# A change to a kernel

A Trainium2 kernel in raw Bass. Each change is traced through the code before it is run; then its result is given, and at the end why.

## The inputs

From the reference program:

~~~python
kernel_name = 'mk_gnn_resnorm_d2_gnn_r64_81f383'
~~~

The reference program's inputs, by name, type and shape:

~~~text
x: float32 [50000, 128]
src: int32 [12500]
dst: int32 [12500]
edge_type_3: int32 [12500]
node_type_3: int32 [50000]
L0_gnn_W0: float32 [128, 128]
L0_gnn_a_src0: float32 [4, 32]
L0_gnn_a_dst0: float32 [4, 32]
L0_gnn_b0: float32 [128]
L0_gnn_W1: float32 [128, 128]
L0_gnn_a_src1: float32 [4, 32]
L0_gnn_a_dst1: float32 [4, 32]
L0_gnn_b1: float32 [128]
L0_gnn_W2: float32 [128, 128]
L0_gnn_a_src2: float32 [4, 32]
L0_gnn_a_dst2: float32 [4, 32]
L0_gnn_b2: float32 [128]
L0_gnn_ln0_g: float32 [128]
L0_gnn_ln0_b: float32 [128]
L0_gnn_ln1_g: float32 [128]
L0_gnn_ln1_b: float32 [128]
L1_gnn_W_e: float32 [3, 128, 128]
L1_gnn_b_e: float32 [3, 128]
L1_gnn_W_n: float32 [3, 128, 512]
L1_gnn_b_n: float32 [3, 128]
~~~

## The kernel

This version passes the check below. Parts that the changes do not touch are left out, as marked.

~~~python
from contextlib import ExitStack
import concourse.bass as bass
from concourse import mybir
ALU = mybir.AluOpType
ACT = mybir.ActivationFunctionType
AX_X = mybir.AxisListType.X
F32 = mybir.dt.float32
I32 = mybir.dt.int32
BF16 = mybir.dt.bfloat16
P = 128
EPS = 1e-5
NEG_SLOPE = 0.2
BIG = 1.0e30
SKIP = 1000000
class Steps:
    def __init__(self, eng, sem):
        self.eng, self.sem, self.base, self.c, self.i, self.per = eng, sem, 0, 0, 0, 0
        self.due = eng.alloc_register("due")
    def enter(self, i, per):
        self.i, self.per, self.c = i, per, 0
    def loop(self, bodies, per):
        self.base, self.c = self.base + self.c, 0
        def leave():
            self.base, self.i, self.per, self.c = self.base + bodies * per, 0, 0, 0
        return leave
    def wait(self, sem, value, first=None):
        if first and not isinstance(value, int):
            self.eng.reg_mov(self.due, value)
            value = self.due
            self.eng.wait_ge(*first)
        self.eng.wait_ge(sem, value)
    def mark(self, ins):
        ins.then_inc(self.sem, 1)
        self.c += 1
        return self.base + self.i * self.per + self.c
    def until(self, mark, first=None):
        self.wait(self.sem, mark, first)
    def did(self, ins, first=None):
        ins.then_inc(self.sem, 1)
        self.c += 1
        self.wait(self.sem, self.base + self.i * self.per + self.c, first)
def run(eng, body, lo, hi, peel=()):
    i = lo
    while i < hi:
        if i in peel:
            body(i)
            i += 1
            continue
        end = min([x for x in peel if x > i] + [hi])
        end = min(end, hi)
        if end - i == 1:
            body(i)
        else:
            with eng.Fori(i, end) as r:
                body(r)
        i = end
def build(nc, a, out):
# ... lines 58 to 60 left out
    A_S = [a[f"L0_gnn_a_src{l}"] for l in range(3)]
# ... lines 62 to 65 left out
    N, D = x.shape
    E = src.shape[0]
    H, C = A_S[0].shape
    K3 = WE.shape[0]
    assert D == P and H * C == P and K3 == 3
    G, Q = 4, 4
    R = G * Q
    SB = P * R
    NS = -(-N // SB)
    LAST = NS - 1
    T = -(-E // P)
    CH = 7
    assert T % (2 * CH) == 0
    IT = T // (2 * CH)
    TU = 2 * CH
    FULL = E // T
    TAIL = E - FULL * T
    assert FULL == P - 1 and 0 < TAIL < T
# ... lines 84 to 95 stand in the diff
    table = [nc.dram_tensor(f"target_rows_{l}", (T * P, D), F32).ap() for l in range(4)]
    src0 = nc.dram_tensor("source_x_rows", (T * P, D), F32).ap()
    hdd = nc.dram_tensor("target_h_rows", (T * P, D), F32).ap()
# ... lines 99 to 101 left out
    def sblocks(ap):
        return ap[0:LAST * SB, :].rearrange("(i p r) d -> i p (r d)", p=P, r=R)
    def tail_block(ap):
        return ap[N - SB:N, :].rearrange("(p r) d -> p (r d)", r=R)
    with ExitStack() as ctx:
        def sb(name, shape, dt=F32):
            return ctx.enter_context(nc.sbuf_tensor(name, shape, dt))
        def sem(name):
            return ctx.enter_context(nc.semaphore(name))
# ... lines 111 to 114 left out
        bank = ctx.enter_context(nc.psum_tensor("bank", [P, 8, 512], F32))
# ... lines 116 to 137 left out
        e_s = sb("e_s", [P, H, T])
        e_f = sb("e_f", [P, H, T])
        fm = sb("fm", [P, H, T])
        mp = sb("mp", [P, H, T + 1])
        ea = sb("ea", [P, H, T])
        es = sb("es", [P, H, T])
        ep = sb("ep", [P, H, T])
        sm = sb("sm", [P, 6, H])
        smr = sb("smr", [H, 2, P])
        smo = sb("smo", [H, P + 1])
        smb = smr[:, 0, :]
        ci = sb("ci", [P, H])
# ... lines 150 to 160 left out
        negns = sb("negns", [P, T])
        negseen = sb("negseen", [P, T])
        unlast = sb("unlast", [P, T])
        last_r = sb("last_r", [P, T])
        more_r = sb("more_r", [P, T])
        none_r = sb("none_r", [P, T])
        keep = sb("keep", [P, T])
# ... lines 168 to 172 left out
        zero = sb("zero", [P, T])
# ... lines 174 to 177 left out
        ident = sb("ident", [P, P])
# ... lines 179 to 232 left out
        d_sel = sem("d_selected")
# ... lines 234 to 241 left out
        q_ev = sem("q_source_h_out")
        q_ea = sem("q_target_h_out")
        q_st = [sem(f"q_h_stored_{h}") for h in range(2)]
        m_dve = sem("m_dve")
# ... lines 246 to 251 stand in the diff
        r_pe = sem("r_pe")
        s_scan = sem("scan_pieces_done")
        f_sq = sem("f_squares_ready")
# ... lines 255 to 295 left out
        def _(sp):
# ... lines 297 to 319 left out
            sp.dma_start(types[:, 0:LAST * R].rearrange("p (i r) -> p i r", r=R),
                         ntype[0:LAST * SB].rearrange("(i p r) -> p i r", p=P, r=R)).then_inc(s_nt, 16)
# ... lines 322 to 326 left out
            def dense(i, beside=None):
                for slot in range(SLOTS):
                    if beside:
                        beside(slot)
                    if slot == Q - 1 and (not isinstance(i, int) or i < LAST):
                        nxt = tail_block(x) if isinstance(i, int) and i + 1 == LAST else sblocks(x)[i + 1, :, :]
                        sp.wait_ge(d_t, 4 * Q * i + Q)
                        sp.dma_start(dx[:, :, :].rearrange("p r d -> p (r d)"), nxt).then_inc(d_ld, 16)
                dest = tail_block(out) if isinstance(i, int) and i == LAST else sblocks(out)[i, :, :]
                for q in range(Q):
                    sp.wait_ge(d_o, Q * i + q + 1)
                    sp.dma_start(dest[:, q * G * D:(q + 1) * G * D],
                                 dy[:, q * G:(q + 1) * G, :].rearrange("p r d -> p (r d)")).then_inc(d_st, 16)
# ... lines 340 to 344 left out
            def p1(l):
                n0 = l * T
                def body(i):
                    for h in range(2):
# ... lines 349 to 351 left out
                        sp.wait_ge(q_ea, n0 + i * TU + (h + 1) * CH)
# ... lines 353 to 357 left out
                for h in range(2):
                    sp.wait_ge(q_ea, n0 + (IT - 1) * TU + (h + 1) * CH)
                    sp.dma_start(chunks(hdd)[2 * (IT - 1) + h, :, :], stage(st3, h)).then_inc(q_st[h], 16)
            def load_h(l, c):
                if c >= 2:
                    sp.wait_ge(p3, l * NM + c - 1)
                sp.dma_start(stage(std_, c % 2), chunks(hdd)[c, :, :]).then_inc(l_h[c % 2], 16)
            def messages(l, slot):
                for c in pieces(slot, NM - 2):
                    load_h(l, c + 2)
# ... lines 368 to 370 left out
            def finish(l, slot):
                for c in pieces(slot, NM):
                    if l == 2 and c >= 2:
                        sp.wait_ge(f_v, l * NM + c - 1)
                        sp.wait_ge(f_sq, l * NM + c - 1)
                        load_x(c)
                    if c >= 2:
                        store_rows(l, c - 2)
            def store_rows(l, c):
                sp.wait_ge(f_out, l * NM + c + 1)
# ... lines 381 to 390 left out
            def typed_targets():
# ... lines 392 to 402 left out
                run(sp, body, 0, IT - 1)
                for h in range(2):
                    store(2 * (IT - 1) + h, h)
            def last_rows():
# ... lines 407 to 413 left out
                run(sp, body, 0, IT - 1)
            run(sp, dense, 0, PRE, (LAST - 1, LAST))
            for l in range(3):
                i = first[l]
                sp.wait_ge(s_g, 16 * T * (l + 1))
                if l == 0:
                    sp.wait_ge(s_sv, 16 * 2 * IT)
                p1(l)
                for h in range(2):
# ... lines 423 to 442 stand in the diff
            sp.wait_ge(s_out, 16 * T)
        @block.gpsimd
        def _(pool):
            pool.memset(ident[:, :], 0.0).then_inc(s_id, 1)
            pool.wait_ge(s_id, 1)
            pool.affine_select(out=ident[:, :], in_=ident[:, :], compare_op=ALU.not_equal, fill=1.0,
                               base=0, pattern=[[-1, P]], channel_multiplier=1).then_inc(s_id, 1)
            for n, (part, value) in enumerate(((dst_i[96:P, :, :], SKIP), (src_i[96:P, :], 0),
                                               (et_i[96:P, :], K3), (dst_i[0:1, 1, 0:1], -1))):
                pool.wait_ge(s_id, n + 2)
                pool.memset(part, value).then_inc(s_id, 1)
# ... lines 454 to 506 left out
            for l in range(1, 4):
                for c in range(NM + 1):
                    if l == 3 and c < NM:
                        h, r = c % 2, rows[:, c * CH:(c + 1) * CH, :]
                        if c == 0:
                            pool.wait_ge(p3, 3 * NM)
                        pool.wait_ge(l_x[h], 32 * (c // 2 + 1))
                        pool.tensor_tensor(r, r, st3[:, h * CH:(h + 1) * CH, :], ALU.add).then_inc(f_x, 1)
                    if c:
                        pool.wait_ge(f_y, (l - 1) * NM + c)
# ... lines 517 to 522 left out
                pool.wait_ge(f_src, l * NM)
# ... lines 524 to 527 left out
            pool.wait_ge(d_st, 16 * Q * NS)
# ... lines 529 to 536 left out
        def _(pe):
            pe.wait_ge(s_w, 16 * 23)
            pe.wait_ge(s_id, 2)
            for l in range(3):
                if l:
                    pe.wait_ge(s_pd, 1 + 2 * l)
                pe.transpose(bank[:, 0, 0:P], wraw[:, l, :], ident[:, :]).then_inc(s_ppe, 1)
                pe.wait_ge(s_pd, 2 + 2 * l)
                pe.matmul(bank[:, 1, 0:2 * H], wtr, amat[:, :], start=True, stop=True).then_inc(s_ppe, 1)
            for j in range(4):
                for n in range(3):
                    pe.transpose(bank[:, 2 + j, n * D:(n + 1) * D], wnraw[:, n, j * D:(j + 1) * D], ident[:, :])
            for n in range(3):
                last = pe.transpose(bank[:, 6, n * D:(n + 1) * D], weraw[:, n, :], ident[:, :])
            last.then_inc(s_ppe, 1)
            pe.wait_ge(s_ready, 1)
            pe.wait_ge(s_b3, 48)
            def bias(dest, off, n, times, stop=True):
                src_ = bias3[:, off:off + n]
# ... lines 556 to 562 stand in the diff
                    buf = dxh if s else dx
                    for j in range(G):
                        last = pe.transpose(bank[:, q, j * D:(j + 1) * D], buf[:, q * G + j, :], ident[:, :])
# ... lines 566 to 577 left out
                def project(q):
                    pe.wait_ge(d_xt, i * 16 + 12 + q + 1)
                    for hh in range(2):
                        if not isinstance(i, int) or i * 8 + q * 2 + hh >= 2:
                            pe.wait_ge(d_sel, i * 8 + q * 2 + hh - 1)
# ... lines 583 to 588 left out
                for u in range(4 * Q + 1):
                    if u < 4 * Q:
                        turn(*divmod(u, Q))
                    if u:
                        s, q = divmod(u - 1, Q)
                        if s < 3:
# ... lines 595 to 600 stand in the diff
                def turn(i, tt):
                    n, h = n0 + i * TU + tt, tt // CH
                    if tt % CH == 0:
# ... lines 604 to 607 left out
                    pe.transpose(bank[:, tt % 2, 0:D], stg[:, tt, :], ident[:, :])
                    pe.transpose(bank[:, tt % 2, D:2 * D], std_[:, tt, :], ident[:, :]).then_inc(q_t, 1)
                def body(i):
                    turn(i, 0)
                    for tt in range(TU):
# ... lines 613 to 616 left out
                        if not isinstance(n, int) or n >= 2:
                            pe.wait_ge(q_ev, n - 1)
                            pe.wait_ge(q_ea, n - 1)
                        for k in range(2):
                            o = bank[:, 2 + 2 * k + tt % 2, 0:WA]
                            bias(o, BO[l], WA, 1)
                            last = pe.matmul(o, xt2[:, tt % 2, k * D:(k + 1) * D], wall[:, l, :],
# ... lines 624 to 637 stand in the diff
                pe.transpose(bank[:, 6, P:2 * P], rowa[:, 1, :], ident[:, :]).then_inc(r_pe, 1)
                pe.wait_ge(r_dve, 2 * l + 2)
                pe.transpose(bank[:, 7, 0:P], rowo[:, 0:P], ident[:, :]).then_inc(r_pe, 1)
            def typed_messages():
                def turn(i, tt):
# ... lines 643 to 647 left out
                    pe.transpose(bank[:, tt % 2, 0:D], stg[:, tt, :], ident[:, :]).then_inc(v_t, 1)
                def apply(i, tt):
# ... lines 650 to 653 left out
                    for k in range(3):
                        o = bank[:, 2 + tt % 2, k * D:(k + 1) * D]
                        pe.matmul(o, bias3[:, BEO + k * D:BEO + (k + 1) * D], ones3[:, :], start=True, stop=True)
                        pe.matmul(o, etm[:, k, tt:tt + 1].broadcast_to((P, D)), identb[:, :],
# ... lines 658 to 670 left out
                def body(i):
                    turn(i, 0)
                    pe.wait_ge(v_et, i + 1)
                    for tt in range(TU + 1):
# ... lines 675 to 677 left out
                            apply(i, tt)
                        if tt:
# ... lines 680 to 686 stand in the diff
                        pe.wait_ge(l_u[h], 16 * (i + 1))
                    if not isinstance(n, int) or n >= 2:
                        pe.wait_ge(u_xt, n - 1)
                    pe.transpose(bank[:, tt % 2, 0:D], std_[:, tt, :], ident[:, :]).then_inc(u_t, 1)
# ... lines 691 to 702 left out
                run(pe, body, 0, IT, (0,))
            run(pe, dense, 0, PRE, (0,))
# ... lines 705 to 719 stand in the diff
        def _(act):
            act.wait_ge(s_ready, 1)
# ... lines 722 to 730 left out
            def dense(i, beside=None, more=True):
                def sums(s, q, tile):
                    for j in range(G):
                        last = nc.scalar.activation(junk[:, j, :], tile(j), ACT.Square,
                                                    accum_out=dstd[:, s, q * G + j:q * G + j + 1])
                    last.then_inc(d_ss, 1)
                    act.wait_ge(d_ss, i * 16 + s * 4 + q + 1)
                    nc.scalar.activation(dstd[:, s, q * G:(q + 1) * G], dstd[:, s, q * G:(q + 1) * G], ACT.Sqrt,
                                         scale=1.0 / D, bias=eps[:, 0:1]).then_inc(d_std, 1)
                def type0(q):
                    for hh in range(2):
                        n = i * 8 + q * 2 + hh
                        act.wait_ge(d_p, n + 1)
                        if not isinstance(n, int) or n >= 2:
                            act.wait_ge(d_sel, n - 1)
                        nc.scalar.activation(dsel[:, 2 * hh:2 * hh + 2, :],
                                             bank[:, 4 + 2 * hh:6 + 2 * hh, 0:D], ACT.Copy).then_inc(d_s0, 1)
                def last_sums(q):
                    act.wait_ge(d_sel, i * 8 + q * 2 + 2)
                    sums(3, q, lambda j: dy[:, q * G + j, :])
                for u in range(4 * Q + 1):
                    if 2 <= u < 4 * Q:
                        turn(i, *divmod(u, Q))
                    if u:
                        s, q = divmod(u - 1, Q)
                        if s < 3:
                            act.wait_ge(d_h, i * 12 + s * 4 + q + 1)
                            sums(s, q, lambda j: bank[:, q, j * D:(j + 1) * D])
                        else:
                            type0(q)
                            if q:
                                last_sums(q - 1)
                        if beside:
                            beside(u - 1)
                if more:
                    for q in range(2):
                        turn(i + 1, 0, q)
                last_sums(Q - 1)
            def ahead(i):
                for q in range(2):
                    turn(i, 0, q)
            def p1(l):
# ... lines 773 to 779 left out
                def body(i):
                    turn(i, 0)
                    for tt in range(TU):
# ... lines 783 to 788 left out
                        nc.scalar.activation(st3[:, tt, :], bank[:, 4 + tt % 2, 0:D], ACT.Copy)
                        nc.scalar.activation(ld[:, bass.ds(i * TU + tt, 1), :],
# ... lines 791 to 798 stand in the diff
            def finish(l, slot):
                for c in pieces(slot, NM):
                    if l == 2:
                        if c:
                            squares(l, c - 1)
                            deviations(l, c - 1)
                        means(c)
                    else:
                        if c:
                            deviations(l, c - 1)
                        squares(l, c)
            def finish_last(l):
                if l == 2:
                    squares(l, NM - 1)
                deviations(l, NM - 1)
            def means(c):
                cs = slice(c % NR * CH, (c % NR + 1) * CH)
                act.wait_ge(f_src, 2 * NM + c + 1 - NR)
# ... lines 817 to 824 left out
            def squares(l, c):
                if l == 2:
                    act.wait_ge(f_mean, 2 * c + 2)
                elif l * NM + c >= NR:
                    act.wait_ge(f_src, l * NM + c + 1 - NR)
# ... lines 830 to 835 left out
            def deviations(l, c):
                cs = slice(c % NR * CH, (c % NR + 1) * CH)
                act.wait_ge(f_v, l * NM + c + 1)
                nc.scalar.activation(csm[:, 2, cs], fmv[:, cs, 1:2].rearrange("p t o -> p (t o)"), ACT.Sqrt,
                                     bias=eps[:, 0:1])
                act.wait_ge(f_sq, l * NM + c + 1)
                nc.scalar.activation(csm[:, 3, cs], csm[:, 1, cs], ACT.Sqrt, scale=1.0 / D, bias=eps[:, 0:1])\
                    .then_inc(f_std, 1)
            def typed_messages():
# ... lines 845 to 850 left out
                def message(i, tt):
                    n = i * TU + tt
                    act.wait_ge(v_w, n + 1)
                    if not isinstance(n, int) or n >= 2:
                        act.wait_ge(v_v, n - 1)
                    nc.scalar.activation(em[:, tt % 2, :], bank[:, 2 + tt % 2, 0:3 * D], ACT.Relu).then_inc(v_m, 1)
# ... lines 857 to 872 left out
            def typed_targets():
# ... lines 874 to 892 left out
                run(act, body, 0, IT, (0,))
            def last_rows():
# ... lines 895 to 902 left out
                run(act, body, 0, IT)
            ahead(0)
            run(act, dense, 0, PRE - 1, (0,))
            dense(PRE - 1, more=False)
# ... lines 907 to 927 stand in the diff
        def _(dve):
            v = nc.vector
            st = Steps(dve, d_dve)
            cut = [0]
            DENSE = 32
# ... lines 933 to 935 left out
            v.memset(zero[:, :], 0.0)
            v.memset(types[:, :], SKIP)
            v.memset(smo[:, 0:1], -BIG)
# ... lines 939 to 941 left out
            for h in range(H):
                v.memset(hm[h * C:(h + 1) * C, h:h + 1], 1.0)
# ... lines 944 to 946 left out
            for off, n in cent:
                st.did(v.tensor_reduce(bmean[:, k:k + n], brow[:, off:off + n * D].rearrange("o (n d) -> o n d", n=n),
                                       AX_X, ALU.add))
                st.did(v.tensor_scalar(bmean[:, k:k + n], bmean[:, k:k + n], 1.0 / D, None, ALU.mult))
                w3 = brow[:, off:off + n * D].rearrange("o (n d) -> o n d", n=n)
                st.did(v.tensor_tensor(w3, w3, bc(bmean[:, k:k + n], D), ALU.subtract))
                if n == 1:
                    v.tensor_scalar(brow[:, BO[k] + D + 2 * H:BO[k] + WA], bmean[:, k:k + 1], -1.0, None, ALU.mult)
                k += n
            st.did(v.tensor_copy(bpart[:, 0, :], brow[:, :]))
            st.did(v.tensor_tensor(brest[:, :], brow[:, :], bpart[:, 0, :], ALU.subtract))
            st.did(v.tensor_copy(bpart[:, 1, :], brest[:, :]))
            st.did(v.tensor_tensor(brest[:, :], brest[:, :], bpart[:, 1, :], ALU.subtract))
            v.tensor_copy(bpart[:, 2, :], brest[:, :]).then_inc(s_pd, 1)
            for l in range(3):
# ... lines 962 to 971 left out
                v.tensor_scalar(wcen[:, l, :], wraw[:, l, :], wmean[:, l:l + 1], None, ALU.subtract)
# ... lines 973 to 979 left out
            st.did(v.tensor_reduce(wmean[:, 4:16], w3, AX_X, ALU.add))
            st.did(v.tensor_scalar(wmean[:, 4:16], wmean[:, 4:16], 1.0 / D, None, ALU.mult))
            st.did(v.tensor_tensor(w3, w3, bc(wmean[:, 4:16], D), ALU.subtract))
            v.tensor_copy(wet[:, :], bank[:, 6, 0:3 * D])
            v.tensor_scalar(centre[:, :], ident[:, :], 1.0 / D, None, ALU.subtract)
            st.did(v.tensor_copy(identb[:, :], ident[:, :]))
# ... lines 986 to 992 left out
            v.tensor_scalar(negns[:, :], ns[:, :], -BIG, None, ALU.mult)
            v.tensor_scalar(keep[:, :], ns[:, :], -1.0, 1.0, ALU.mult, ALU.add)
            v.tensor_scalar(unlast[:, :], lastf[:, :], BIG, -BIG, ALU.mult, ALU.add)
            v.tensor_copy(last_r[:, :], lastf[:, ::-1])
            st.did(v.tensor_scalar(more_r[:, :], lastf[:, ::-1], -1.0, 1.0, ALU.mult, ALU.add))
            st.did(v.tensor_tensor_scan(none_r[:, :], more_r[:, :], zero[:, :], 1.0, ALU.mult, ALU.add))
            st.did(v.tensor_scalar(lastf[:, :], lastf[:, :], -float(SKIP), float(SKIP), ALU.mult, ALU.add))
            st.did(v.tensor_tensor(lastf[:, :], lastf[:, :], dst_f[:, 0, :], ALU.add))
            v.tensor_copy(put_i[:, :], lastf[:, :]).then_inc(s_put, 1)
            st.did(v.tensor_tensor_scan(kept[:, :], ns[:, :], ns[:, :], 0.0, ALU.max, ALU.max))
            st.did(v.tensor_scalar(negseen[:, :], kept[:, :], -BIG, None, ALU.mult))
# ... lines 1004 to 1014 stand in the diff
                    dve.wait_ge(d_std, i * 16 + s * 4 + q + 1)
                    st.did(v.reciprocal(drs[:, s, q * G:(q + 1) * G], dstd[:, s, q * G:(q + 1) * G]))
                if not isinstance(i, int) or i:
                    dve.wait_ge(d_st, i * 16 * Q)
                for l in range(3):
                    for q in range(Q):
                        rstd(q, l)
                        v.tensor_tensor(dxh[:, q * G:(q + 1) * G, :],
                                        bank[:, q, :].rearrange("p (g d) -> p g d", g=G),
                                        bc(drs[:, l, q * G:(q + 1) * G], D), ALU.mult).then_inc(d_xh, 1)
                        beside(l * Q + q)
                def recip(q):
                    dve.wait_ge(d_std, i * 16 + 12 + q + 1)
                    return st.mark(v.reciprocal(drs[:, 3, q * G:(q + 1) * G], dstd[:, 3, q * G:(q + 1) * G]))
                def norm(q, mark):
                    st.until(mark)
                    g = slice(q * G, (q + 1) * G)
                    v.tensor_tensor(dy[:, g, :], dy[:, g, :], bc(drs[:, 3, g], D), ALU.mult).then_inc(d_o, 1)
# ... lines 1033 to 1036 left out
                for q in range(Q):
                    for hh in range(2):
# ... lines 1039 to 1042 left out
                        if hh:
                            beside(3 * Q + q)
# ... lines 1045 to 1050 left out
                        st.until(mark)
                        v.scalar_tensor_tensor(out=dy[:, g, :], in0=dxh[:, g, :], scalar=2.0,
                                               in1=dsel[:, 2 * hh:2 * hh + 2, :],
# ... lines 1054 to 1073 stand in the diff
                    for tt in range(TU):
                        n = n0 + i * TU + tt
                        b = bank[:, 2 + tt % 2, :].rearrange("p (o n) -> p o n", o=1)
                        dve.wait_ge(q_h, n + 1)
# ... lines 1078 to 1163 stand in the diff
                dest = msg_f[:, :, ts].rearrange("p (h c) t -> p t h c", h=H)
                v.tensor_tensor(dest, rows[:, ts, :].rearrange("p t (h c) -> p t h c", h=H),
                                heads(e_s, c * CH, CH), ALU.mult)
                dve.wait_ge(l_h[h], 16 * (l * IT + c // 2 + 1))
                st.did(v.tensor_tensor(hs, hs, heads(e_f, c * CH, CH), ALU.mult))
                d2 = msg_f[:, :, ts].rearrange("p f t -> p t f")
                v.tensor_tensor(d2, d2, std_[:, h * CH:(h + 1) * CH, :], ALU.add).then_inc(p3, 1)
            def scan(a_of, c):
                for h in range(H):
                    f = msg_f[:, c + h * C, :]
                    last = v.tensor_tensor_scan(f, a_of(h), f, 0.0, ALU.mult, ALU.add)
                return last
            def carry(l, p_of, after):
                dve.wait_ge(*after)
                for h in range(H):
                    v.tensor_copy(rowa[:, 0, h * C:(h + 1) * C], p_of(h)[:, T - 1:T].broadcast_to((P, C)))
# ... lines 1180 to 1182 left out
                v.tensor_tensor_scan(rowo[:, 1:P + 1], rowt[:, 0, :], rowt[:, 1, :], 0.0, ALU.mult, ALU.add)\
# ... lines 1184 to 1186 left out
            def fix(p_of, c):
                for h in range(H):
                    f = msg_f[:, c + h * C, :]
                    last = v.scalar_tensor_tensor(out=f, in0=p_of(h), scalar=cin[:, bass.ds(c + h * C, 1)],
                                                  in1=f, op0=ALU.mult, op1=ALU.add)
                return last
            def finish(l, c):
                h, cs = c % 2, slice(c % NR * CH, (c % NR + 1) * CH)
                hs = slice(h * CH, (h + 1) * CH)
                if l * NM + c >= NR:
                    dve.wait_ge(f_src, l * NM + c + 1 - NR)
                o = stg[:, hs, :]
                if l * IT + c // 2:
                    dve.wait_ge(f_st[h], 16 * (l * IT + c // 2))
                done = st.mark(v.tensor_tensor(o.rearrange("p t (h c) -> p t h c", h=H),
                                               msg_f[:, :, c * CH:(c + 1) * CH].rearrange("p (h c) t -> p t h c", h=H),
                                               heads(es, c * CH, CH), ALU.mult))
                if l == 2:
                    dve.wait_ge(l_x[h], 32 * (c // 2 + 1))
                    st.until(done)
                    done = st.mark(v.tensor_tensor(o, o, std_[:, hs, :], ALU.add))
                st.until(done)
                for j in range(CH):
                    last = v.bn_stats(fst6[:, j, :], o[:, j, :])
                done = st.mark(last)
                if c:
                    reciprocals(l, c - 1)
                st.until(done)
                for j in range(CH):
                    last = v.bn_aggr(fmv[:, c % NR * CH + j, :], fst6[:, j, :])
                last.then_inc(f_v, 1)
                if c:
                    normalise(l, c - 1)
            def reciprocals(l, c):
                cs = slice(c % NR * CH, (c % NR + 1) * CH)
                dve.wait_ge(f_std, l * NM + c + 1)
                v.reciprocal(csm[:, 4:6, cs], csm[:, 2:4, cs]).then_inc(f_y, 1)
            def normalise(l, c):
                dve.wait_ge(f_y, l * NM + c + 1)
# ... lines 1226 to 1230 left out
            def typed_messages():
# ... lines 1232 to 1241 left out
                def body(i):
                    DP = 1 + TU
# ... lines 1244 to 1254 left out
                leave = st.loop(IT, 1 + TU)
                run(dve, body, 0, IT, (0,))
                leave()
            def typed_targets():
                def chunk(h):
                    hs = slice(h * CH, (h + 1) * CH)
                    v.scalar_tensor_tensor(out=stg[:, hs, :], in0=std_[:, hs, :], scalar=2.0, in1=stg[:, hs, :],
                                           op0=ALU.mult, op1=ALU.add).then_inc(u_y, 1)
                def body(i):
                    DP = 1 + TU
                    st.enter(i, DP)
                    st.did(v.tensor_copy(ntc[:, :, :], ntm[:, :, bass.ds(i * TU, TU)]))
                    for tt in range(TU):
                        n = i * TU + tt
                        st.wait(u_s0, n + 1, met)
                        for k in range(2):
                            ins = v.copy_predicated(stg[:, tt, :], ntc[:, k, tt:tt + 1].broadcast_to((P, D)),
# ... lines 1272 to 1274 left out
                        ins.then_inc(u_sel, 1)
# ... lines 1276 to 1279 left out
                leave = st.loop(IT, 1 + TU)
                run(dve, body, 0, IT, (0,))
                leave()
            def last_rows():
                def chunk(i, h):
# ... lines 1285 to 1287 left out
                    st.did(v.tensor_tensor(o, kept[:, bass.ds(c * CH, CH)].rearrange("p (t o) -> p t o", o=1)
                                           .broadcast_to((P, CH, D)),
                                           cin.rearrange("p (o f) -> p o f", o=1).broadcast_to((P, CH, D)),
                                           ALU.mult))
                    st.did(v.tensor_tensor(o, o, msg_f[:, :, bass.ds(c * CH, CH)].rearrange("p f t -> p t f"),
                                           ALU.add))
                    dve.wait_ge(l_w[h], 16 * (i + 1))
                    v.tensor_tensor(o, o, std_[:, hs, :], ALU.add).then_inc(w_y, 1)
                    dve.wait_ge(w_sq, c + 1)
                    v.tensor_reduce(csm[:, 0, hs], st3[:, hs, :], AX_X, ALU.add).then_inc(w_v, 1)
                    dve.wait_ge(w_std, c + 1)
                    st.did(v.reciprocal(csm[:, 4, hs], csm[:, 0, hs]))
                    v.tensor_tensor(rows[:, bass.ds(c * CH, CH), :], o, bc(csm[:, 4, hs], D), ALU.mult)\
                        .then_inc(u_o, 1)
                def body(i):
                    st.enter(i, 6)
                    for h in range(2):
                        chunk(i, h)
                    assert st.c == 6
                leave = st.loop(IT, 6)
                run(dve, body, 0, IT)
                leave()
            run_dense(0, PRE, (0,))
            a_gat, p_gat = (lambda h: ea[:, h, :]), (lambda h: ep[:, h, :])
            for l in range(3):
                i = first[l]
# ... lines 1314 to 1330 stand in the diff
            st.did(last)
# ... lines 1332 to 1340 stand in the diff
        *(f"L0_gnn_{n}{l}" for l in range(3) for n in ("W", "a_src", "a_dst", "b")),
        "L0_gnn_ln0_g", "L0_gnn_ln0_b", "L0_gnn_ln1_g", "L0_gnn_ln1_b",
        "L1_gnn_W_e", "L1_gnn_b_e", "L1_gnn_W_n", "L1_gnn_b_n"]
# ... lines 1344 to 1359 left out
~~~

## The check

Each version is built for the chip and then run in the instruction-level simulator with its race detector on. The run must end, and the outputs must be finite and agree with the reference within bounds. A version can fail by a data race, a semaphore race, a deadlock, NaN or inf, wrong values, a read of memory that it has not written, or a refusal by the build. The simulator fills memory that was never written with NaN and refuses most reads of bytes that still belong to an earlier tile.

## Change 1, to the kernel above

~~~diff
--- before.py
+++ after.py
@@ -84,12 +84,15 @@
     WA = P + 2 * H + 1
     assert N % (NS * R) == 0 and N // (NS * R) <= P
     MB = [0, 4, 10]
-    PRE, FILL = 5, (3, 3, 0)
+    PRE, FILL = 5, (2, 2, 0)
     NM = 2 * IT
     first = [PRE]
     for l in range(3):
-        first.append(first[l] + 4 + FILL[l])
-    assert first[3] == NS - 2
+        first.append(first[l] + 5 + FILL[l])
+    assert first[3] == NS - 1
+    SOFTMAX = {0: 0, 1: 1, 3: 2, 4: 3, 6: 4, 7: 5, 9: 6, 10: 7}
+    TRIPS = {1: 0, 2: 1, 4: 2, 5: 3, 8: 4, 10: 5}
+    EXPS = 7
     SLOTS = 4 * Q
     def pieces(slot, n):
         return range(n * slot // SLOTS, n * (slot + 1) // SLOTS)
@@ -246,6 +249,7 @@
         m_act = sem("m_act")
         m_pe = sem("m_pe")
         m_log = sem("logit_weights_ready")
+        m_ci = sem("softmax_carries_read")
         p3 = sem("messages_written")
         l_h = [sem(f"target_h_loaded_{h}") for h in range(2)]
         r_dve = sem("r_dve")
@@ -423,20 +427,20 @@
                     sp.wait_ge(q_st[h], (l + 1) * IT * 16)
                 for c in range(2):
                     load_h(l, c)
-                dense(i, lambda slot: messages(l, slot))
-                dense(i + 1)
+                dense(i)
+                dense(i + 1, lambda slot: messages(l, slot))
                 dense(i + 2)
+                dense(i + 3)
                 if l == 2:
                     for c in range(2):
                         load_x(c)
-                dense(i + 3, lambda slot: finish(l, slot))
+                dense(i + 4, lambda slot: finish(l, slot))
                 for c in range(NM - 2, NM):
                     store_rows(l, c)
-                run(sp, dense, i + 4, first[l + 1], (LAST - 1, LAST))
+                run(sp, dense, i + 5, first[l + 1], (LAST - 1, LAST))
             typed_targets()
             sp.wait_ge(s_g, 16 * T * 4)
             typed_messages()
-            dense(NS - 2)
             dense(NS - 1)
             last_rows()
             sp.wait_ge(d_st, 16 * Q * NS)
@@ -556,7 +560,7 @@
                 if times > 1:
                     src_ = src_.rearrange("k (o n) -> k o n", o=1).broadcast_to((3, times, n))
                 return pe.matmul(dest, ones3[:, :], src_, start=True, stop=stop)
-            def dense(i):
+            def dense(i, beside=None):
                 def turn(s, q):
                     if s:
                         pe.wait_ge(d_xh, i * 12 + (s - 1) * 4 + q + 1)
@@ -595,6 +599,8 @@
                             layer(s, q)
                         else:
                             project(q)
+                        if beside:
+                            beside(u - 1)
             def p1(l):
                 n0 = l * T
                 pe.wait_ge(d_sel, 8 * first[l])
@@ -624,14 +630,23 @@
                                              start=False, stop=True, skip_group_check=True)
                         last.then_inc(q_h, 1)
                 run(pe, body, 0, IT, (0,) if l == 0 else ())
-            def logits(l):
-                for n, k in enumerate((2, 0, 1) if l else (0, 1)):
-                    pe.wait_ge(m_dve, MB[l] + 2 * n + 1)
+            def trip(l, n):
+                k, back = ((2, 0, 1)[n // 2], n % 2)
+                if l == 0 and k == 2:
+                    return
+                pe.wait_ge(m_dve, MB[l] + n + (1 if l else -1))
+                if back:
+                    pe.transpose(bank[:, 7, 0:H], smb if k == 2 else smo[:, 0:P], ident[0:H, 0:H]).then_inc(m_pe, 1)
+                else:
                     pe.transpose(bank[0:H, 6, 0:P], sm[:, 2 * k, :], ident[:, :])
                     pe.transpose(bank[0:H, 6, P:2 * P], sm[:, 2 * k + 1, :], ident[:, :]).then_inc(m_pe, 1)
-                    pe.wait_ge(m_dve, MB[l] + 2 * n + 2)
-                    pe.transpose(bank[:, 7, 0:H], smb if k == 2 else smo[:, 0:P], ident[0:H, 0:H])\
-                        .then_inc(m_pe, 1)
+            def softmax(l, slot):
+                if slot == 0:
+                    pe.wait_ge(d_sel, 8 * first[l])
+                if slot in TRIPS:
+                    trip(l, TRIPS[slot])
+                if slot == 11:
+                    pe.wait_ge(m_ci, l + 1)
             def carry(l):
                 pe.wait_ge(r_dve, 2 * l + 1)
                 pe.transpose(bank[:, 6, 0:P], rowa[:, 0, :], ident[:, :])
@@ -680,7 +695,7 @@
                             project(i, tt - 1)
                 run(pe, body, 0, IT, (0,))
             def typed_targets():
-                pe.wait_ge(d_sel, 8 * (NS - 2))
+                pe.wait_ge(d_sel, 8 * (NS - 1))
                 def turn(i, tt):
                     n, h = i * TU + tt, tt // CH
                     if tt % CH == 0:
@@ -705,15 +720,16 @@
             for l in range(3):
                 i = first[l]
                 p1(l)
-                logits(l)
-                dense(i)
+                pe.wait_ge(q_ev, (l + 1) * T)
+                pe.wait_ge(q_ea, (l + 1) * T)
+                dense(i, lambda slot: softmax(l, slot))
                 dense(i + 1)
+                dense(i + 2)
                 carry(l)
-                dense(i + 2)
-                run(pe, dense, i + 3, first[l + 1])
+                dense(i + 3)
+                run(pe, dense, i + 4, first[l + 1])
             typed_targets()
             typed_messages()
-            dense(NS - 2)
             dense(NS - 1)
             carry(3)
         @block.scalar
@@ -791,8 +807,8 @@
                                              bank[:, 4 + tt % 2, D:D + 2 * H].rearrange("p (o n) -> p o n", o=1),
                                              ACT.Copy).then_inc(q_ea, 1)
                 run(act, body, 0, IT, (0,) if l == 0 else ())
-            def logits(l):
-                for k in range(3):
+            def softmax(l, slot):
+                for k in range(3 if slot == EXPS else 0):
                     act.wait_ge(m_log, 3 * l + k + 1)
                     buf = (ea, e_s, e_f)[k]
                     nc.scalar.activation(buf[:, :, :], buf[:, :, :], ACT.Exp).then_inc(m_act, 1)
@@ -907,21 +923,20 @@
             for l in range(3):
                 i, end = first[l], first[l + 1]
                 p1(l)
-                logits(l)
                 ahead(i)
-                dense(i)
-                dense(i + 1, more=False)
-                ahead(i + 2)
-                dense(i + 2)
-                dense(i + 3, lambda slot: finish(l, slot), more=end > i + 4)
+                dense(i, lambda slot: softmax(l, slot))
+                dense(i + 1)
+                dense(i + 2, more=False)
+                ahead(i + 3)
+                dense(i + 3)
+                dense(i + 4, lambda slot: finish(l, slot), more=end > i + 5)
                 finish_last(l)
-                if end > i + 4:
-                    run(act, dense, i + 4, end - 1)
+                if end > i + 5:
+                    run(act, dense, i + 5, end - 1)
                     dense(end - 1, more=False)
             typed_targets()
             typed_messages()
-            ahead(NS - 2)
-            dense(NS - 2)
+            ahead(NS - 1)
             dense(NS - 1, more=False)
             last_rows()
         @block.vector
@@ -1004,11 +1019,10 @@
             st.did(v.tensor_scalar(kept[:, :], kept[:, :], -1.0, 1.0, ALU.mult, ALU.add))
             dve.wait_ge(s_nt, 32)
             met = (s_ms, 2)
-            def dense(i, beside=None, extra=0):
+            def dense(i, beside=None):
                 if not beside:
+                    st.enter(i - cut[0], DENSE)
                     beside = (lambda slot: None)
-                DP = DENSE + extra
-                st.enter(i - cut[0], DP)
                 for k in range(2):
                     v.tensor_scalar(dmk[:, k, :], types[:, bass.ds(i * R, R)], float(k + 1), None, ALU.is_equal)
                 def rstd(q, s):
@@ -1054,20 +1068,16 @@
                                                op0=ALU.mult, op1=ALU.add).then_inc(d_sel, 1)
                 for q in range(Q - 2, Q):
                     norm(q, recip(q))
-                assert st.c == DP, st.c
             def run_dense(lo, hi, peel=()):
                 cut[0] = lo
                 leave = st.loop(hi - lo, DENSE)
                 run(dve, dense, lo, hi, peel)
                 leave()
-            def dense_beside(i, piece, n, extra):
-                cut[0] = i
-                leave = st.loop(1, DENSE + extra)
-                def beside(slot):
+            def beside(piece, n):
+                def at(slot):
                     for c in pieces(slot, n):
                         piece(c)
-                dense(i, beside, extra)
-                leave()
+                return at
             def p1(l):
                 n0 = l * T
                 def body(i):
@@ -1078,86 +1088,99 @@
                         v.tensor_copy(rows[:, bass.ds(i * TU + tt, 1), :], b[:, :, 0:D])
                         v.tensor_copy(ls[:, bass.ds(i * TU + tt, 1), :], b[:, :, D:WA]).then_inc(q_ev, 1)
                 run(dve, body, 0, IT)
-            def logits(l):
+            def softmax(l, slot):
                 def lrelu(dest, a_, b_):
                     st.did(v.tensor_tensor(dest[:, :, :], a_, b_, ALU.add))
                     st.did(v.scalar_tensor_tensor(out=dest[:, :, :], in0=dest[:, :, :], scalar=NEG_SLOPE,
                                                   in1=dest[:, :, :], op0=ALU.mult, op1=ALU.max))
+                def summary(k, product, value):
+                    v.tensor_copy(sm[:, k, :], product)
+                    v.tensor_copy(sm[:, k + 1, :], value[:, :, T - 1:T].rearrange("p h o -> p (h o)")).then_inc(m_dve, 1)
+                def answer(n):
+                    dve.wait_ge(m_pe, MB[l] + n + (1 if l else -1))
+                    if n % 2:
+                        ins = v.tensor_copy(ci[:, :], bank[:, 7, 0:H])
+                        if n == 5:
+                            ins.then_inc(m_ci, 1)
+                            dve.wait_ge(m_ci, l + 1)
+                        else:
+                            st.did(ins)
+                    else:
+                        r = bank[0:H, 6, 0:2 * P].rearrange("h (k p) -> h k p", k=2)
+                        st.did(v.tensor_copy(smr[:, :, :], r if n else r[:, :, ::-1]))
                 lsv, ldv = (b[:, :, :].rearrange("p t h -> p h t") for b in (ls, ld))
-                dve.wait_ge(q_ea, (l + 1) * T)
-                dve.wait_ge(q_ev, (l + 1) * T)
-                pe0 = MB[l]
                 row = (lambda z: z[:, :].rearrange("p (o t) -> p o t", o=1).broadcast_to((P, H, T)))
-                of_target = ldv[:, H:2 * H, :]
-                if l:
+                m = mp[:, :, 1:T + 1]
+                step = SOFTMAX.get(slot)
+                if step == 0:
+                    dve.wait_ge(q_ea, (l + 1) * T)
+                    dve.wait_ge(q_ev, (l + 1) * T)
+                if step == 0 and l:
                     st.did(v.tensor_tensor(fm[:, :, :], ldv[:, H:2 * H, ::-1], row(last_r), ALU.mult))
                     for h in range(H):
                         last = v.tensor_tensor_scan(fm[:, h, :], more_r[:, :], fm[:, h, :], 0.0, ALU.mult, ALU.add)
                     st.did(last)
-                    v.tensor_copy(sm[:, 4, :], none_r[:, T - 1:T].broadcast_to((P, H)))
-                    v.tensor_copy(sm[:, 5, :], fm[:, :, T - 1:T].rearrange("p h o -> p (h o)")).then_inc(m_dve, 1)
-                    dve.wait_ge(m_pe, pe0 + 1)
+                    summary(4, none_r[:, T - 1:T].broadcast_to((P, H)), fm)
+                if step == 1 and l:
                     v.memset(smo[:, 0:1], 0.0)
-                    st.did(v.tensor_copy(smr[:, :, :], bank[0:H, 6, 0:2 * P]
-                                         .rearrange("h (k p) -> h k p", k=2)[:, :, ::-1]))
+                    answer(0)
                     st.did(v.tensor_tensor_scan(smo[:, 1:P + 1], smr[:, 0, :], smr[:, 1, :], 0.0,
                                                 ALU.mult, ALU.add))
                     v.tensor_copy(smb, smo[:, P - 1::-1]).then_inc(m_dve, 1)
-                    dve.wait_ge(m_pe, pe0 + 2)
-                    st.did(v.tensor_copy(ci[:, :], bank[:, 7, 0:H]))
+                if step == 2:
+                    of_target = ldv[:, H:2 * H, :]
+                    if l:
+                        answer(1)
+                        for h in range(H):
+                            last = v.scalar_tensor_tensor(out=fm[:, h, :], in0=none_r[:, :], scalar=ci[:, h:h + 1],
+                                                          in1=fm[:, h, :], op0=ALU.mult, op1=ALU.add)
+                        st.did(last)
+                        of_target = fm[:, :, ::-1]
+                    lrelu(e_s, lsv[:, 0:H, :], of_target)
+                    lrelu(e_f, ldv[:, 0:H, :], ldv[:, H:2 * H, :])
+                    st.did(v.tensor_tensor(e_f[:, :, :], e_f[:, :, :], row(unlast), ALU.add))
+                    st.did(v.tensor_tensor(fm[:, :, :], e_s[:, :, :], e_f[:, :, :], ALU.max))
                     for h in range(H):
-                        last = v.scalar_tensor_tensor(out=fm[:, h, :], in0=none_r[:, :], scalar=ci[:, h:h + 1],
-                                                      in1=fm[:, h, :], op0=ALU.mult, op1=ALU.add)
+                        last = v.tensor_tensor_scan(fm[:, h, :], negns[:, :], fm[:, h, :], -BIG, ALU.add, ALU.max)
                     st.did(last)
-                    of_target = fm[:, :, ::-1]
-                    pe0 += 2
-                lrelu(e_s, lsv[:, 0:H, :], of_target)
-                lrelu(e_f, ldv[:, 0:H, :], ldv[:, H:2 * H, :])
-                st.did(v.tensor_tensor(e_f[:, :, :], e_f[:, :, :], row(unlast), ALU.add))
-                st.did(v.tensor_tensor(fm[:, :, :], e_s[:, :, :], e_f[:, :, :], ALU.max))
-                for h in range(H):
-                    last = v.tensor_tensor_scan(fm[:, h, :], negns[:, :], fm[:, h, :], -BIG, ALU.add, ALU.max)
-                st.did(last)
-                v.tensor_copy(sm[:, 0, :], negseen[:, T - 1:T].broadcast_to((P, H)))
-                v.tensor_copy(sm[:, 1, :], fm[:, :, T - 1:T].rearrange("p h o -> p (h o)")).then_inc(m_dve, 1)
-                dve.wait_ge(m_pe, pe0 + 1)
-                st.did(v.tensor_copy(smr[:, :, :], bank[0:H, 6, 0:2 * P].rearrange("h (k p) -> h k p", k=2)))
-                if l:
-                    st.did(v.memset(smo[:, 0:1], -BIG))
-                v.tensor_tensor_scan(smo[:, 1:P + 1], smr[:, 0, :], smr[:, 1, :], -BIG, ALU.add, ALU.max)\
-                    .then_inc(m_dve, 1)
-                dve.wait_ge(m_pe, pe0 + 2)
-                st.did(v.tensor_copy(ci[:, :], bank[:, 7, 0:H]))
-                v.tensor_copy(mp[:, :, 0:1].rearrange("p h o -> p (h o)"), ci[:, :])
-                for h in range(H):
-                    last = v.scalar_tensor_tensor(out=mp[:, h, 1:T + 1], in0=negseen[:, :], scalar=ci[:, h:h + 1],
-                                                  in1=fm[:, h, :], op0=ALU.add, op1=ALU.max)
-                st.did(last)
-                m = mp[:, :, 1:T + 1]
-                st.did(v.tensor_tensor(ea[:, :, :], mp[:, :, 0:T], m, ALU.subtract))
-                v.tensor_tensor(ea[:, :, :], ea[:, :, :], row(negns), ALU.add).then_inc(m_log, 1)
-                v.tensor_tensor(e_s[:, :, :], e_s[:, :, :], m, ALU.subtract).then_inc(m_log, 1)
-                v.tensor_tensor(e_f[:, :, :], e_f[:, :, :], m, ALU.subtract).then_inc(m_log, 1)
-                dve.wait_ge(m_act, 3 * l + 3)
-                st.did(v.tensor_tensor(es[:, :, :], e_s[:, :, :], e_f[:, :, :], ALU.add))
-                for h in range(H):
-                    v.tensor_tensor_scan(es[:, h, :], ea[:, h, :], es[:, h, :], 0.0, ALU.mult, ALU.add)
-                    last = v.tensor_tensor_scan(ep[:, h, :], ea[:, h, :], zero[:, :], 1.0, ALU.mult, ALU.add)
-                st.did(last)
-                v.tensor_copy(sm[:, 2, :], ep[:, :, T - 1:T].rearrange("p h o -> p (h o)"))
-                v.tensor_copy(sm[:, 3, :], es[:, :, T - 1:T].rearrange("p h o -> p (h o)")).then_inc(m_dve, 1)
-                dve.wait_ge(m_pe, pe0 + 3)
-                v.memset(smo[:, 0:1], 0.0)
-                st.did(v.tensor_copy(smr[:, :, :], bank[0:H, 6, 0:2 * P].rearrange("h (k p) -> h k p", k=2)))
-                v.tensor_tensor_scan(smo[:, 1:P + 1], smr[:, 0, :], smr[:, 1, :], 0.0, ALU.mult, ALU.add)\
-                    .then_inc(m_dve, 1)
-                dve.wait_ge(m_pe, pe0 + 4)
-                st.did(v.tensor_copy(ci[:, :], bank[:, 7, 0:H]))
-                for h in range(H):
-                    last = v.scalar_tensor_tensor(out=es[:, h, :], in0=ep[:, h, :], scalar=ci[:, h:h + 1],
-                                                  in1=es[:, h, :], op0=ALU.mult, op1=ALU.add)
-                st.did(last)
-                st.did(v.reciprocal(es[:, :, :], es[:, :, :]))
+                    summary(0, negseen[:, T - 1:T].broadcast_to((P, H)), fm)
+                if step == 3:
+                    answer(2)
+                    if l:
+                        st.did(v.memset(smo[:, 0:1], -BIG))
+                    v.tensor_tensor_scan(smo[:, 1:P + 1], smr[:, 0, :], smr[:, 1, :], -BIG, ALU.add, ALU.max)\
+                        .then_inc(m_dve, 1)
+                if step == 4:
+                    answer(3)
+                    v.tensor_copy(mp[:, :, 0:1].rearrange("p h o -> p (h o)"), ci[:, :])
+                    for h in range(H):
+                        last = v.scalar_tensor_tensor(out=mp[:, h, 1:T + 1], in0=negseen[:, :], scalar=ci[:, h:h + 1],
+                                                      in1=fm[:, h, :], op0=ALU.add, op1=ALU.max)
+                    st.did(last)
+                    st.did(v.tensor_tensor(ea[:, :, :], mp[:, :, 0:T], m, ALU.subtract))
+                    v.tensor_tensor(ea[:, :, :], ea[:, :, :], row(negns), ALU.add).then_inc(m_log, 1)
+                    v.tensor_tensor(e_s[:, :, :], e_s[:, :, :], m, ALU.subtract).then_inc(m_log, 1)
+                    v.tensor_tensor(e_f[:, :, :], e_f[:, :, :], m, ALU.subtract).then_inc(m_log, 1)
+                if step == 5:
+                    dve.wait_ge(m_act, 3 * l + 3)
+                    st.did(v.tensor_tensor(es[:, :, :], e_s[:, :, :], e_f[:, :, :], ALU.add))
+                    for h in range(H):
+                        v.tensor_tensor_scan(es[:, h, :], ea[:, h, :], es[:, h, :], 0.0, ALU.mult, ALU.add)
+                        last = v.tensor_tensor_scan(ep[:, h, :], ea[:, h, :], zero[:, :], 1.0, ALU.mult, ALU.add)
+                    st.did(last)
+                    summary(2, ep[:, :, T - 1:T].rearrange("p h o -> p (h o)"), es)
+                if step == 6:
+                    v.memset(smo[:, 0:1], 0.0)
+                    answer(4)
+                    v.tensor_tensor_scan(smo[:, 1:P + 1], smr[:, 0, :], smr[:, 1, :], 0.0, ALU.mult, ALU.add)\
+                        .then_inc(m_dve, 1)
+                if step == 7:
+                    answer(5)
+                    for h in range(H):
+                        last = v.scalar_tensor_tensor(out=es[:, h, :], in0=ep[:, h, :], scalar=ci[:, h:h + 1],
+                                                      in1=es[:, h, :], op0=ALU.mult, op1=ALU.add)
+                    st.did(last)
+                    st.did(v.reciprocal(es[:, :, :], es[:, :, :]))
             def message(l, c):
                 h, ts = c % 2, slice(c * CH, (c + 1) * CH)
                 hs = std_[:, h * CH:(h + 1) * CH, :].rearrange("p t (h c) -> p t h c", h=H)
@@ -1314,17 +1337,18 @@
                 if l == 0:
                     dve.wait_ge(s_sv, 16 * 2 * IT)
                 p1(l)
-                logits(l)
-                dense_beside(i, lambda c: message(l, c), NM, NM)
+                dense(i, lambda slot: softmax(l, slot))
+                dense(i + 1, beside(lambda c: message(l, c), NM))
                 dve.wait_ge(p3, (l + 1) * NM)
-                dense_beside(i + 1, lambda c: scan(a_gat, c).then_inc(s_scan, 1), C, 0)
+                dense(i + 2, beside(lambda c: scan(a_gat, c).then_inc(s_scan, 1), C))
                 carry(l, p_gat, (s_scan, 2 * l * C + C))
-                dense_beside(i + 2, lambda c: fix(p_gat, c).then_inc(s_scan, 1), C, 0)
+                dense(i + 3, beside(lambda c: fix(p_gat, c).then_inc(s_scan, 1), C))
                 dve.wait_ge(s_scan, 2 * (l + 1) * C)
-                dense_beside(i + 3, lambda c: finish(l, c), NM, NM * (3 if l == 2 else 2))
+                dense(i + 4, beside(lambda c: finish(l, c), NM))
                 reciprocals(l, NM - 1)
                 normalise(l, NM - 1)
-                run_dense(i + 4, first[l + 1])
+                if FILL[l]:
+                    run_dense(i + 5, first[l + 1])
             dve.wait_ge(s_ntg, 16 * T)
             for k in range(2):
                 last = v.tensor_scalar(ntm[:, k, :], nt_i[:, :], float(k + 1), None, ALU.is_equal)
@@ -1332,9 +1356,7 @@
             typed_targets()
             typed_messages()
             dve.wait_ge(v_put, T)
-            a_typed, half = (lambda h: keep[:, :]), C // 2
-            dense_beside(NS - 2, lambda c: scan(a_typed, c).then_inc(s_scan, 1), half, 0)
-            dense_beside(NS - 1, lambda c: scan(a_typed, c + half).then_inc(s_scan, 1), half, 0)
+            dense(NS - 1, beside(lambda c: scan(lambda h: keep[:, :], c).then_inc(s_scan, 1), C))
             carry(3, lambda h: kept[:, :], (s_scan, 7 * C))
             last_rows()
 _INS = ["x", "src", "dst", "edge_type_3", "node_type_3",
~~~

### Trace

1. Hunks in order.
 - Constants: FILL becomes (2,2,0), each layer takes 5+FILL tiles, and SOFTMAX, TRIPS and EXPS slot tables are new.
 - Semaphore `m_ci` is new.
 - SP: `messages` moves to tile i+1, `finish` to i+4, and one trailing dense is dropped.
 - PE: dense gains `beside`. `logits` becomes `trip`/`softmax` over banks 6 and 7, with `m_dve`, `m_pe`, `m_ci`. `typed_targets` waits for 8*(NS-1). Two q waits come before dense(i), and carry moves one tile later.
 - ACT: the Exps go to slot 7, and the `ahead`/`more` flags move.
 - DVE: the step counter is no longer entered when `beside` is given. `logits` is cut into eight steps, the message/scan/fix/finish tiles shift by one, and the final scan takes one tile of C pieces.

2. Tile arithmetic. Old: first = 5, 12, 19, 23, and the old assert `first[3] == NS - 2` gives NS = 25. New: 5, 5+7=12, 19, 19+5=24 = NS-1. The new assert holds. Tiles covered: 0..4, 5..11, 12..18, 19..23, then 24. On SP for l=2, dense(23) is called with an int, 23 = LAST-1, so `nxt` is `tail_block(x)`, and `run(sp, dense, 24, 24, ...)` is empty. On PE, dense(19..22) are explicit and `run(pe, dense, 23, 24)` runs 23 once. On ACT l=0: end=12, i+5=10, so `more` is true, then run(10,11) and dense(11, more=False). For l=2, `24 > 24` is false, so nothing follows. On DVE, `if FILL[l]` skips l=2. Every engine runs tiles 0..24 once.

3. Does the DVE step counter survive without `enter`? After `leave`, i=per=c=0 and base is absolute, so `mark` returns base+c with c growing over softmax, dense(i)..dense(i+4). The next `st.loop` sets `self.base + self.c`, then zeroes c. A loop body of plain dense enters with DENSE = 32, which is the count the old assert proved with extra=0. Marks held across a `beside` call are absolute integers. For l=2 no run_dense follows; `st.did(last)` continues the count and `st.loop(IT, 1 + TU)` folds it in. The counter stays right.

4. Semaphore numbers. MB = [0, 4, 10]. For l=0, trips 0 and 1 return early because k=2. Trip 2 waits m_dve 0+2-1 = 1, trip 5 waits 4. For l=1, trip 0 waits 4+0+1 = 5 and trip 5 waits 10; for l=2, 11 to 16. DVE increments once each in steps 0, 1, 2, 3, 5, 6 (l=0: steps 2, 3, 5, 6), so trip n follows increment n. `answer(n)` uses the same formula on m_pe, one increment per trip. Operand rows: n//2 = 0, 1, 2 gives k = 2, 0, 1, so PE reads sm 4/5, 0/1, 2/3, and summaries are written as `summary(4..)`, `summary(0..)`, `summary(2..)` in that order. The counts agree.

5. Can the slot placement deadlock? PE at slot k has done turn(k+1), which waits for d_xh of DVE slot k-3, and its own layer(k), before `beside(k)`. ACT slot k has done sums(k); DVE slot k has waited d_std for k.
 - PE slot 1 (trip 0) needs DVE slot 0; DVE slot 1 answers trip 0, and its d_std needs layer(1), issued before PE's beside(1).
 - PE slot 2 needs DVE slot 1; DVE slot 3 answers trip 1 from PE slot 2.
 - PE slot 4 needs DVE slot 3; DVE slot 4 needs layer(4), issued ahead of trip 2, then trip 2.
 - PE slot 5 needs DVE slot 4; DVE slot 6 needs trip 3.
 - ACT slot 7 needs m_log from DVE slot 6, after sums(7) are queued; DVE slot 7 needs m_act from ACT slot 7.
 - PE slot 8 needs DVE slot 7; DVE slot 9 needs trip 4; PE slot 10 needs DVE slot 9; DVE slot 10 needs trip 5; PE slot 11 needs m_ci from DVE slot 10.
 
 Each wait points to an earlier point of the order, so there is no cycle.

6. PSUM banks. Softmax holds banks 6 and 7 for slots 1..10 while dense uses `bank[:, q, ...]`, banks 0..3, for layers. Is the previous tile's projection in 6/7 consumed? `pe.wait_ge(d_sel, 8 * first[l])` at slot 0 covers eight selects per earlier tile, and ACT's dsel read precedes the select through d_s0. Does project, at slots 12 and on, overwrite 6/7 too early? Bank 6's last read is `answer(4)`, waited by `st.did` before the scan that increments m_dve, on which trip 5 waited. Bank 7's last read is the ci copy with `ins.then_inc(m_ci, 1)`, and PE waits m_ci l+1 at slot 11, before slot 12's project. The Trainium skill's PSUM page makes any two engines on one bank and quadrant a collision; here each pair has a wait between.

7. p1's banks against dense(i). Formerly the logits chain implied that p1 had been drained. Dense(i)'s turns write banks 0 to 3 at once, while p1's outputs sit in banks 2..5, read by DVE and ACT. The added waits `q_ev` and `q_ea` at (l+1)*T cover both last reads, with T increments of each per layer.

8. Same-engine dependencies in the split DVE code. The Vector page warns that a same-engine read after write needs a semaphore.
 - `ci`: `st.did(ins)`, or for n=5 a DVE wait on m_ci itself.
 - `smr`: st.did.
 - fm, ep, es: did before `summary`.
 - The smo memset now precedes `answer(0)` and `answer(4)`; the earlier PE readers of smo (trip 5 of the previous layer, trip 3) were already answered through m_pe, so the overwrite is safe. The scan writes only smo[:, 1:], and PE's read comes behind the later m_dve.
 - `smb` is overwritten in answer(2) after trip 1 was answered.
 - For l=0, steps 0 and 1 are skipped apart from the q waits, and smo[:, 0:1] is the initial -BIG.

9. ACT ordering against carry. With `more=True`, ACT waits for the next tile's transposes before `last_sums(Q-1)`, which would hang if PE sat in carry waiting for DVE. The carry is now between i+2 and i+3 on PE and DVE; ACT has `dense(i + 2, more=False)` then `ahead(i + 3)`. At tile 24, `ahead(NS - 1)` and more=False stand before carry(3). Dense(i) and dense(i+1) are followed directly by a tile, so more=True suits them.

10. SP order. The two initial load_h go out before dense(i), with the rows in hdd secured by the q_st waits. Messages at i+1 wait p3 from DVE's messages, also at i+1, and DVE's slots 0..2 need no load that SP holds back. load_x still comes after the fix tile. s_scan: 6C from the layers plus C from the last tile equals `7 * C`. The tail tile's overlapping out rows: DVE's `dve.wait_ge(d_st, i * 16 * Q)` holds tile 24 until tile 23's stores have landed.

11. Operands: the transposes, scans and copies keep their old forms. In `summary`, both arguments have shape [P, H]. The name `beside` is a parameter inside dense and the helper outside it, so the calls resolve. Unseen: the bodies of PE's turn, layer and project, and the typed passes' waits; the printed `d_sel >= 8*(NS-1)` covers tile 23 before typed_targets.

12. Weighing: the tile cover, counters, slot order and banks all close. The riskiest new access is trip 5's bank 7 transpose, read by DVE shortly before project reuses that bank; `pe.wait_ge(m_ci, l + 1)` closes it. The remaining doubt lies in unprinted waits. Forecast: it passes.

Verdict before the run: it passes the check (chance of passing: 86 in 100).

### Result

The version passed the check.

## Why change 1 passed

A near version failed with a data race:

~~~text
PsumBankConflict: PSUM bank conflict (core 0): PE WRITE(bank) and the earlier DVE READ(bank) both use PSUM bank 2, partitions 0-31, and nothing orders them: the earlier instruction is DVE instruction #569 and engine PE is only synchronized with DVE instructions through #567.
Prior Instruction I-16286 : DVE TensorCopy out=[dt.float32@ls_set:R[DVE_tmp_16291][[882, 128], [1, 9]]] in=[dt.float32@bank_set+1152:[[4096, 128], [1, 9]]]  update:S[q_source_h_out]++1
[cut]
~~~

From that version to this one:

~~~diff
--- before.py
+++ after.py
@@ -721,4 +721,6 @@
                 i = first[l]
                 p1(l)
+                pe.wait_ge(q_ev, (l + 1) * T)
+                pe.wait_ge(q_ea, (l + 1) * T)
                 dense(i, lambda slot: softmax(l, slot))
                 dense(i + 1)
~~~

It holds because PE drains the p1 pass before the dense tile reuses its banks. Removing the old `logits(l)` on PE also removed its first `m_dve` wait. DVE raised `m_dve` only after its own `q_ea` and `q_ev` waits for the whole layer, so that wait had ordered PE behind p1's readers.

Now `dense(i, lambda slot: softmax(l, slot))` follows p1 at once, and its turns write `bank[:, q, ...]`, banks 0 to 3. Inside p1, PE waits for `q_ev` and `q_ea` only up to `n - 1`. At the last chunk that guarantees T-2 increments, so the last two chunks may still be unread. Chunk T-2 has an even `tt` and lies in bank 2.

The near version lacks `pe.wait_ge(q_ev, (l + 1) * T)` and its `q_ea` twin. Its message names a DVE copy of 9 columns at element 1152 (bank 2, column 128) that increments `q_source_h_out`, which is the `ls` copy. PE is synchronized only through #567, two DVE instructions earlier, and p1 issues two copies per chunk. The part of the message shown does not name the PE instruction; it is likely dense's transpose into bank 2.

The message states the rule, and the Trainium skill's PSUM page agrees: two engines must not touch one bank and quadrant unordered. The run shows only bank 2; what the `q_ea` wait alone prevents is not run.

On a chip. No chip run of this version is shown, and a pass in the simulator leaves that open.

The trace in hindsight. The forecast was right. Step 7 decided it: it named the removed logits chain, banks 2 and 3 shared between p1 and dense, and the two added waits. One statement is false, without effect: step 11 gives both arguments of `summary` the shape [P, H], but `value` (`fm` or `es`) is [P, H, T], and only its last column, sliced inside `summary`, is [P, H]. Step 12 named bank 7 as the riskiest access; the near run broke at step 7's place instead. Step 6 rested on a left-out `d_s0` wait before the select, and step 10 on loads whose spacing depends on `NM = 2 * IT`, whose value the code does not print. Step 11 itself marked PE's turn, layer and project as unseen. The pass settles these doubts for the simulator only.

To carry over. When a change moves or removes a block whose first wait also drained an earlier phase's PSUM readers, check that the next writer of those banks has its own wait for the last reads. A double-buffer wait on `n - 1` leaves the final two chunks uncovered.
